# A change to a kernel

A Trainium2 kernel in Tile for eight cores. Each change is traced through the code before it is run; then its result is given, and at the end why.

## The inputs

From the reference program:

~~~python
kernel_name = 'mk_sandwich_d1_jaxref_r4_cc52a4'
_drawn_inputs = setup_float32
def setup_float32(seed: int=0):
    np.random.seed(seed)
    _w = jnp.asarray
    def _L0_attn_setup():
        import jax, jax.numpy as jnp
        import numpy as np
        import math
        D_MODEL = 256
        NUM_HEADS = 16
        key = jax.random.key(0)
        k1, k2, k3 = jax.random.split(key, 3)
        B, S = (2, 512)
        x = jax.random.normal(k1, (B, S, D_MODEL), dtype=jnp.float32)
        W_kqv = jax.random.normal(k2, (D_MODEL, 3 * D_MODEL), dtype=jnp.float32) * (1.0 / math.sqrt(D_MODEL))
        m = jax.random.normal(k3, (NUM_HEADS, 1, 1), dtype=jnp.float32)
        return {'x': x, 'W_kqv': W_kqv, 'm': m}
    _L0_attn_in = _L0_attn_setup()
    def _L0_ffn_setup():
        import jax, jax.numpy as jnp
        import numpy as np
        D_IN, D_HID = (256, 1024)
        def _ternary(key, shape):
            return jax.random.randint(key, shape, -1, 2).astype(jnp.float32)
        def _tlin(x, w, s):
            return jnp.einsum('bsi,oi->bso', x, w) * s
        key = jax.random.key(0)
        ks = jax.random.split(key, 12)
        inv = lambda fan: 1.0 / np.sqrt(fan).astype(np.float32)
        return {'x': jax.random.normal(ks[0], (4, 512, D_IN), dtype=jnp.float32), 'w1_w': _ternary(ks[1], (D_HID, D_IN)), 'w1_s': jax.random.uniform(ks[2], (D_HID,), dtype=jnp.float32) * inv(D_IN), 'w2_w': _ternary(ks[3], (D_HID, D_IN)), 'w2_s': jax.random.uniform(ks[4], (D_HID,), dtype=jnp.float32) * inv(D_IN), 'h1_w': _ternary(ks[5], (D_HID, D_HID)), 'h1_s': jax.random.uniform(ks[6], (D_HID,), dtype=jnp.float32) * inv(D_HID), 'h2_w': _ternary(ks[7], (D_HID, D_HID)), 'h2_s': jax.random.uniform(ks[8], (D_HID,), dtype=jnp.float32) * inv(D_HID), 'w3_w': _ternary(ks[9], (D_IN, D_HID)), 'w3_s': jax.random.uniform(ks[10], (D_IN,), dtype=jnp.float32) * inv(D_HID)}
    _L0_ffn_in = _L0_ffn_setup()
    _d = {'L0_attn_x': _L0_attn_in['x'], 'L0_attn_W_kqv': _L0_attn_in['W_kqv'], 'L0_attn_m': _L0_attn_in['m'], 'L0_ffn_w1_w': _L0_ffn_in['w1_w'], 'L0_ffn_w1_s': _L0_ffn_in['w1_s'], 'L0_ffn_w2_w': _L0_ffn_in['w2_w'], 'L0_ffn_w2_s': _L0_ffn_in['w2_s'], 'L0_ffn_h1_w': _L0_ffn_in['h1_w'], 'L0_ffn_h1_s': _L0_ffn_in['h1_s'], 'L0_ffn_h2_w': _L0_ffn_in['h2_w'], 'L0_ffn_h2_s': _L0_ffn_in['h2_s'], 'L0_ffn_w3_w': _L0_ffn_in['w3_w'], 'L0_ffn_w3_s': _L0_ffn_in['w3_s']}
    _x0 = _d['L0_attn_x']
    _d['L0_attn_x'] = jax.random.normal(jax.random.fold_in(jax.random.key(0), 1), (2, 2048, 256), dtype=_x0.dtype)
    del _x0
    return _d
def setup_float32(seed=0):
    import zlib
    import numpy as np
    out = dict(_drawn_inputs(seed))
    spreads = {}
    factors = {}
    for name, (base, spread) in spreads.items():
        noise = np.random.default_rng([zlib.crc32(name.encode()), seed]).standard_normal(out[name].shape)
        drawn = base * np.exp(spread * noise) if base else spread * noise
        out[name] = jnp.asarray(drawn.astype(out[name].dtype))
    for name, factor in factors.items():
        out[name] = (out[name] * factor).astype(out[name].dtype)
    return out
def setup_inputs():
    return {k: jnp.asarray(v).astype(jnp.bfloat16) for k, v in setup_float32(0).items()}
~~~

## The kernel

This version passes the check below. Parts that the changes do not touch are left out, as marked.

~~~python
import contextlib
import numpy as np
import ml_dtypes
import concourse.bass as bass
from concourse import mybir
BF = mybir.dt.bfloat16
F32 = mybir.dt.float32
I32 = mybir.dt.int32
ALU = mybir.AluOpType
ACT = mybir.ActivationFunctionType
EPS = 1e-5
S = 2048
D = 256
H = 16
HID = 1024
KVW = 784
GRAM_MAX = 3.74
NT = 4
def input_shard_spec():
    return {"L0_attn_x": ("core_a", None, None)}
def _tables():
    bf = ml_dtypes.bfloat16
# ... lines 23 to 50 left out
    def __init__(self, cost, fn, banks=0, gate=None):
        self.cost, self.fn, self.banks, self.gate = cost, fn, banks, gate
class Stream:
    def __init__(self, pieces):
        self.pieces = pieces
        self.ready = 0.0
def kernel(tc, ins, outs):
# ... lines 58 to 72 left out
    PE = mybir.EngineType.PE
    AC = mybir.EngineType.Activation
    DV = mybir.EngineType.DVE
    PL = mybir.EngineType.Pool
    with contextlib.ExitStack() as st:
        const = st.enter_context(tc.sbuf_pool(name="const", bufs=1))
        stat = st.enter_context(tc.sbuf_pool(name="stat", bufs=6))
# ... lines 80 to 86 left out
        def shared(name, mid):
            return const.tile([128, 1024], BF, name=name)[:].rearrange("p (m w) -> p m w", m=mid)
        xk0 = shared("r0", 4)
        xk1 = const.tile([128, 4, D], BF, name="xk1")[:]
        xo = shared("r1", 4)
        own_k = const.tile([128, 128], BF, name="own_k")
        xq = const.tile([128, NT, D], BF, name="xq")
        wsb = const.tile([128, 2, 3 * D], BF, name="wsb")
        ident = const.tile([128, 128], BF, name="ident")
        aug_k = const.tile([128, 512], BF, name="aug_k")
        aug_q = const.tile([128, 512], BF, name="aug_q")
        strip = const.tile([128, 32], BF, name="strip")
        sel = const.tile([128, 3], F32, name="sel")
        mt = const.tile([128, 4], BF, name="mt")
        neg_half = const.tile([128, 4], F32, name="neg_half")
        warm = const.tile([128, 512], BF, name="warm")
        heads = const.tile([128, 128], F32, name="heads")
        causal = const.tile([128, 512], BF, name="causal")
        ones = const.tile([128, 1], F32, name="ones")
        flag = const.tile([1, 1], I32, name="flag")
# ... lines 107 to 133 left out
        def load_t(name, rows, cols):
            w = ins[name]
            t_ = const.tile([128, cols // 128, rows], BF, name=name + "_T")
            nc.sync.dma_start_transpose(out=t_[:], in_=w[:, :])
            return t_
        def load_s(name, rows):
            sb = const.tile([128, rows], BF, name=name + "_b")[:]
            nc.sync.dma_start(out=sb, in_=ins[name][:].unsqueeze(0).broadcast_to([128, rows]))
            return sb
# ... lines 143 to 149 left out
        k512 = const.tile([128, 4], F32, name="k512")
        kcol = const.tile([128, 4, 4], F32, name="kcol")
        kaug = const.tile([128, 4, 128], BF, name="kaug")
        qcol = const.tile([128, 4], F32, name="qcol")
        cneg = const.tile([128, 4], F32, name="cneg")
        qaug = const.tile([128, 4, 512], BF, name="qaug")
        wkp = shared("r2", 2).rearrange("p c (h e) -> p c h e", e=32)
        wqp = const.tile([128, 2, H, 32], BF, name="wqp")
        kv = const.tile([128, 16, KVW], BF, name="kv")
        kvs = const.tile([128, 2, KVW], BF, name="kvs")
        kvr = [const.tile([128, 2, 4, KVW], BF, name=f"kvr{n}") for n in range(2)]
# ... lines 161 to 168 left out
        z01 = const.tile([128, 2048], F32, name="z01")
        h01 = [const.tile([128, 2048], BF, name=f"h{li}_0") for li in range(2)]
        pdall = const.tile([128, 10, 4, 128], BF, name="pdall")
# ... lines 172 to 181 left out
        INF = 1e9
        HOP = 0.15
# ... lines 184 to 188 left out
        def on(eng, after, cost):
            clk[eng] = max(clk[eng], after + HOP) + cost
            return clk[eng]
        def at(t, fn):
            events.append((t, len(events), fn))
        def rstd_of(mv, n):
            r = stat.tile([128, 4], F32, name="rstd")
            nc.vector.tensor_scalar(out=r[:, 0:n], in0=mv, scalar1=EPS, scalar2=None, op0=ALU.add)
            nc.gpsimd.tensor_tensor(out=r[:, 0:n], in0=r[:, 0:n], in1=neg_half[:, 0:n], op=ALU.pow)
            return r
        srcs = {0: (xk0, (0, 1, 2, 3)), 1: (xk1, (0, 1, 2, 3)), "o": (xo, (2, 3)), "q": (xq, (1, 2, 3))}
        xh, mvs, rs = {}, {}, {}
        def ln_stats(n, j):
            src, js = srcs[n]
            if j == js[0]:
                mvs[n] = stat.tile([128, 4, 2], F32, name="mv")
            bs = stat.tile([128, 6], F32, name="bs")
            nc.vector.bn_stats(out=bs[:], in_=src[:, j, :])
            nc.vector.bn_aggr(out=mvs[n][:, j - js[0], :], in_=bs[:])
            return 0.42
        def ln_rstd(n):
            js = srcs[n][1]
            rs[n] = rstd_of(mvs[n][:, 0 : len(js), 1], len(js))
            t = on("pool", clk["dve"] + 0.07, 0.98)
            if n != 0:
                at(t, lambda: ln_norm(n))
            return 0.07
        def ln_norm(n):
            src, js = srcs[n]
            xh[n] = work.tile([128, 4, D], BF, name="xh")
            for k, j in enumerate(js):
                nc.vector.tensor_scalar(
                    out=xh[n][:, k, :], in0=src[:, j, :], scalar1=mvs[n][:, k, 0:1], scalar2=rs[n][:, k : k + 1],
                    op0=ALU.subtract, op1=ALU.mult,
                )
            when["xh", n] = on("dve", 0.0, 0.257 * len(js))
        qa, xt = {}, {}
        def evac(eng, done, cost):
            t = on(eng, done, cost)
            bank_free.append(t + HOP)
            return t
        def tr_piece(n, done):
            m = len(srcs[n][1])
            pst = ps_m.tile([128, 2, 512], BF, name="ps")
            xt[n] = shared("r3", 2) if n == 0 else const.tile([128, 2, 128 * m], BF, name=f"xt_{n}")[:]
            for lo in range(0, m, 2):
                hi = min(lo + 2, m)
                for j in range(lo, hi):
                    for c in range(2):
                        nc.tensor.transpose(
                            pst[:, c, 128 * j : 128 * (j + 1)], xh[n][:, j, 128 * c : 128 * (c + 1)], ident[:]
                        )
                part = slice(128 * lo, 128 * hi)
                nc.vector.tensor_copy(out=xt[n][:, :, part], in_=pst[:, :, part])
            proj.ready = evac("dve", done, 0.5)
            if n == 0:
# ... lines 245 to 249 left out
        def q_piece(t, done):
            ps = ps_m.tile([128, 4, 128], F32, name="ps")
            qa[t] = const.tile([128, 4, 128], BF, name=f"qa{t}")
            for g in range(4):
                for c in range(2):
                    if t == 0:
                        xv = xt[0].rearrange("p c (r i) -> p c r i", i=4)
                        rhs = xv[:, c, :, bass.ds(pid_t, 1)].rearrange("p r o -> p (r o)")
                    else:
                        rhs = xt["q"][:, c, 128 * (t - 1) : 128 * t]
                    nc.tensor.matmul(
# ... lines 261 to 266 left out
        def k_piece(n, g, done):
            ps = ps_m.tile([128, 4, 128], F32, name="ps")
            for c in range(2):
                nc.tensor.matmul(
                    ps[:], lhsT=wkp[:, c, 4 * g : 4 * g + 4, :], rhs=xt[n][:, c, :], start=(c == 0), stop=(c == 1)
                )
            nc.vector.scalar_tensor_tensor(
                out=ka[:, 4 * n : 4 * n + 4, g, :], in0=ps[:], scalar=kcol[:, n, g : g + 1],
                in1=aug_k[:].rearrange("p (k c) -> p k c", k=4), op0=ALU.add, op1=ALU.add,
            )
            when["k", n, g] = evac("dve", done, 0.66)
        def v_piece(n, jj, done):
            ps = ps_m.tile([128, 2, D], F32, name="ps")
            for u in range(2):
                j = 2 * jj + u
                for c in range(2):
                    nc.tensor.matmul(
                        ps[:, u, :], lhsT=xt[n][:, c, 128 * j : 128 * (j + 1)], rhs=wsb[:, c, 512:768],
                        start=(c == 0), stop=(c == 1),
                    )
            j0 = 4 * n + 2 * jj
            nc.scalar.copy(out=va[:, j0 : j0 + 2, :, 0:16], in_=ps[:].rearrange("p u (h e) -> p u h e", e=16))
            when["v", n, jj] = evac("act", done, 0.48)
        def own_k_piece(n, done):
            ps = ps_m.tile([128, 4, 128], F32, name="ps")
            for g in range(4):
                for c in range(2):
                    nc.tensor.matmul(
                        ps[:, g, :], lhsT=wkp[:, c, 4 * g : 4 * g + 4, :], rhs=xt["o"][:, c, 128 * (n - 2) : 128 * (n - 1)],
                        start=(c == 0), stop=(c == 1),
                    )
            nc.vector.scalar_tensor_tensor(
                out=kas[:, n - 2], in0=ps[:], scalar=k512[:, n : n + 1], in1=kaug[:], op0=ALU.add, op1=ALU.add
            )
            evac("dve", done, 0.66)
        def own_v_piece(n, done):
            ps = ps_m.tile([128, D], F32, name="ps")
# ... lines 304 to 339 left out
        while p_ < len(banks):
            n = 3 if len(units) % 2 == 0 else 2
            unit = [b for b in banks[p_ : p_ + n] if b[0] == banks[p_][0]]
            units.append(unit)
            p_ += len(unit)
        NU = len(units)
        sps, pts, otile, attn = {}, {}, {}, {}
        WIN, ENOUGH, SLOW = 3.413, 3060, 1.625
        cols = {-1: ENOUGH}
        dense = [0]
        QUOTA = 2000
        def window():
            return int((clk["pe"] + 8.6) / WIN)
        def fast():
            return cols.get(window() - 1, 0) >= ENOUGH
        def pe_time(start, cost, n):
            clk["pe"] = start
            while cost > 1e-9:
                k = window()
                room = WIN * (k + 1) - 8.6 - clk["pe"] + 1e-6
                slow = 1.0 if fast() else SLOW
                part = min(cost, room / slow)
                cols[k] = cols.get(k, 0) + n * part / cost
                n -= n * part / cost
                cost -= part
                clk["pe"] += part * slow
            cols[window()] = cols.get(window(), 0) + n
        def lagging():
            k = window()
            gone = (clk["pe"] + 8.6 - WIN * k) / WIN
            return cols.get(k, 0) < (ENOUGH + 300) * gone
        def emit_qk(u):
            n = 3 if u % 2 == 0 else 2
            ps = ps_s.tile([128, n, 512], F32, name=f"s{n}")
            sps[u] = ps
            for kk in range(4):
                for b, (t, s, h) in enumerate(units[u]):
                    g, a = h // 4, h % 4
                    lo = 32 * kk if s == t else 0
                    nc.tensor.matmul(
                        ps[:, b, 128 * kk + lo : 128 * kk + 128],
                        lhsT=ka[32 * a : 32 * a + 21, 4 * s + kk, g, :],
                        rhs=qa[t][32 * a : 32 * a + 21, g, lo:128],
                        start=True, stop=True,
                    )
        def strided(base, dims):
            return bass.AP(tensor=base.tensor, offset=base.offset, ap=[base.ap[0]] + dims)
        def emit_exp(u):
            n = 3 if u % 2 == 0 else 2
            ps = sps.pop(u)
            diag = [b for b, (t, s, h) in enumerate(units[u]) if s == t]
            full = [b for b, (t, s, h) in enumerate(units[u]) if s != t]
            src = {}
            if diag:
                d0, d1 = diag[0], diag[-1] + 1
                nd = d1 - d0
                base = ps[:, d0, 0:32]
                strips = strided(base, [[512, nd], [160, 4], [1, 32]])
                mk = strip[:].unsqueeze(1).unsqueeze(1).broadcast_to([128, nd, 4, 32])
                nc.vector.tensor_tensor(out=strips, in0=strips, in1=mk, op=ALU.add)
                pd = pdiag[n, (u // 2) % 2]
                for b in diag:
                    src[b] = pd
            if full:
                f0, f1 = full[0], full[-1] + 1
                pt = ppool.tile([128, n, 4, 128], BF, name=f"pt{n}")
                for b in full:
                    src[b] = pt
                nc.scalar.activation(
                    out=pt[:, f0:f1].rearrange("p a k q -> p a (k q)"), in_=ps[:, f0:f1, :], func=ACT.Exp
                )
            if diag:
                for kk in range(4):
                    lo = 32 * kk
                    nc.scalar.activation(
                        out=pd[:, d0:d1, kk, lo:128], in_=ps[:, d0:d1, 128 * kk + lo : 128 * kk + 128], func=ACT.Exp
                    )
            pts[u] = src
        def emit_pv(u):
            src = pts.pop(u)
            for b, (t, s, h) in enumerate(units[u]):
                first = s == 0 and h == 0
                if first:
                    otile[t] = ps_o.tile([128, H, 17], F32, name="o")
                for kk in range(4):
                    nc.tensor.matmul(
                        otile[t][:, h, :], lhsT=src[b][:, b, kk, :], rhs=va[:, 4 * s + kk, h, :],
                        start=(first and kk == 0), stop=(s == t and kk == 3), skip_group_check=True,
                    )
                if s == t and h == H - 1:
                    o = otile[t]
                    rec = stat.tile([128, H], F32, name="rec")
                    nc.vector.reciprocal(rec[:], o[:, :, 16])
                    at = work.tile([128, H, 16], F32, name="at")
                    nc.vector.tensor_tensor(
                        out=at[:], in0=o[:, :, 0:16], in1=rec[:].unsqueeze(2).broadcast_to([128, H, 16]), op=ALU.mult
                    )
                    attn[t] = at
        gram = {}
        def gram_rows():
            ps = ps_m.tile([128, 4, 128], F32, name="ps")
            for j in range(4):
                for c in range(2):
                    w = wsb[:, c, 128 * j : 128 * (j + 1)]
                    nc.tensor.matmul(ps[:, j, :], lhsT=w, rhs=w, start=(c == 0), stop=(c == 1))
            ab = work.tile([128, 4, 128], F32, name="th")
            nc.scalar.activation(out=ab[:], in_=ps[:], func=ACT.Abs)
            gram["abs"] = ab
        def gram_check():
            ab = gram["abs"]
            nc.gpsimd.tensor_tensor(
                out=ab[:], in0=ab[:], in1=heads[:].unsqueeze(1).broadcast_to([128, 4, 128]), op=ALU.mult
            )
            rows = stat.tile([128, 4], F32, name="rows")
            nc.vector.tensor_reduce(out=rows[:], in_=ab[:], axis=mybir.AxisListType.X, op=ALU.add)
            nc.vector.tensor_scalar(out=rows[:], in0=rows[:], scalar1=GRAM_MAX, scalar2=None, op0=ALU.is_le)
            gram["rows"] = rows
        def gram_flag(done):
            ps = ps_m.tile([128, 512], F32, name="ps")
            for j in range(4):
                nc.tensor.matmul(
                    ps[0:1, 0:1], lhsT=ones[:], rhs=gram["rows"][:, j : j + 1], start=(j == 0), stop=(j == 3)
                )
            nc.vector.tensor_scalar(out=flag[:], in0=ps[0:1, 0:1], scalar1=511.5, scalar2=None, op0=ALU.is_lt)
            evac("dve", done, 0.1)
        def slow_ln(src):
            mv = stat.tile([128, 4, 2], F32, name="mv")
            for j in range(4):
                bs = stat.tile([128, 6], F32, name="bs")
                nc.vector.bn_stats(out=bs[:], in_=src[:, j, :])
                nc.vector.bn_aggr(out=mv[:, j, :], in_=bs[:])
            r = rstd_of(mv[:, :, 1], 4)
            hat = work.tile([128, 4, D], BF, name="xh")
            pst = ps_m.tile([128, 2, 512], BF, name="ps")
            for j in range(4):
                nc.vector.tensor_scalar(
                    out=hat[:, j, :], in0=src[:, j, :], scalar1=mv[:, j, 0:1], scalar2=r[:, j : j + 1],
                    op0=ALU.subtract, op1=ALU.mult,
                )
                for c in range(2):
                    nc.tensor.transpose(
                        pst[:, c, 128 * j : 128 * (j + 1)], hat[:, j, 128 * c : 128 * (c + 1)], ident[:]
                    )
            xts = slow["xts"]
            nc.vector.tensor_copy(out=xts, in_=pst[:])
            return xts
        slow = {}
        def max_pass(chunks):
            ks = h01[0][:].rearrange("p (g k) -> p g k", g=4)
            qs = h01[1][:].rearrange("p (t g r) -> p t g r", t=4, g=4)
            mx = slow["mx"]
            if chunks[0] == 0:
                nc.vector.memset(mx, -3.0e38)
                xts = slow_ln(xq)
                for t in range(4):
                    ps = ps_m.tile([128, 4, 128], F32, name="ps")
                    for g in range(4):
                        for c in range(2):
                            nc.tensor.matmul(
                                ps[:, g, :], lhsT=wqp[:, c, 4 * g : 4 * g + 4, :],
                                rhs=xts[:, c, 128 * t : 128 * (t + 1)], start=(c == 0), stop=(c == 1),
                            )
                    nc.vector.tensor_tensor(
                        out=qs[:, t], in0=ps[:], in1=qaug[:, :, 128 * t : 128 * (t + 1)], op=ALU.add
                    )
            for n in chunks:
                xs = slow["xs"]
                nc.gpsimd.dma_start(out=xs, in_=x[0, 512 * n : 512 * (n + 1), :].rearrange("(j p) d -> p j d", p=128))
                xts = slow_ln(xs)
                for g in range(4):
                    ps = ps_m.tile([128, 512], F32, name="ps")
                    for c in range(2):
                        nc.tensor.matmul(
                            ps[:], lhsT=wkp[:, c, 4 * g : 4 * g + 4, :], rhs=xts[:, c, :], start=(c == 0), stop=(c == 1)
                        )
                    nc.vector.scalar_tensor_tensor(
                        out=ks[:, g, :], in0=ps[:], scalar=kcol[:, n, g : g + 1], in1=aug_k[:],
                        op0=ALU.add, op1=ALU.add,
                    )
                for t in range(n, 4):
                    for h0, nh in ((0, 3), (3, 2), (5, 3), (8, 2), (10, 3), (13, 2), (15, 1)):
                        w = 2 if nh == 2 else 3
                        ps = ps_s.tile([128, w, 512], F32, name=f"s{w}")
                        for b in range(nh):
                            g, a = (h0 + b) // 4, (h0 + b) % 4
                            nc.tensor.matmul(
                                ps[:, b, :], lhsT=qs[32 * a : 32 * a + 21, t, g, :],
                                rhs=ks[32 * a : 32 * a + 21, g, :], start=True, stop=True,
                            )
                        if t == n:
                            nc.vector.tensor_tensor(
                                out=ps[:, 0:nh, :], in0=ps[:, 0:nh, :],
                                in1=causal[:].unsqueeze(1).broadcast_to([128, nh, 512]), op=ALU.add,
                            )
                        nc.vector.tensor_reduce(
                            out=mx[:, t, n, h0 : h0 + nh], in_=ps[:, 0:nh, :], axis=mybir.AxisListType.X, op=ALU.max
                        )
        def max_apply():
            mx, m2 = slow["mx"], slow["m2"]
            top = slow["top"]
            nc.vector.tensor_reduce(
                out=top, in_=mx.rearrange("p t n h -> p t h n"), axis=mybir.AxisListType.X, op=ALU.max
            )
            nc.vector.memset(m2, 0.0)
            for t in range(4):
                nc.vector.tensor_scalar(
                    out=m2.rearrange("p g (a e) -> p g a e", e=32)[:, :, :, 20],
                    in0=top[:, t, :].rearrange("p (g a) -> p g a", a=4), scalar1=-1.0, scalar2=None, op0=ALU.mult,
                )
                ps = ps_m.tile([128, 4, 128], F32, name="ps")
                for g in range(4):
                    nc.tensor.matmul(ps[:, g, :], lhsT=m2[:, g, :], rhs=ident[:], start=True, stop=True)
                dst = qa[0][:] if t == 0 else qaug[:, :, 128 * t : 128 * (t + 1)]
                nc.vector.tensor_tensor(out=dst, in0=dst, in1=ps[:], op=ALU.add)
        def guard(done):
            slow["mx"] = z01[:, 0:256].rearrange("p (t n h) -> p t n h", t=4, n=4)
            slow["top"] = z01[:, 256:320].rearrange("p (t h) -> p t h", t=4)
            slow["m2"] = z01[:, 320:576].bitcast(BF).rearrange("p (g c) -> p g c", g=4)
            slow["xs"] = z01[:, 576:1088].bitcast(BF).rearrange("p (j d) -> p j d", j=4)
            slow["xts"] = z01[:, 1088:1600].bitcast(BF).rearrange("p (c k) -> p c k", c=2)
            unsafe = nc.values_load(flag[:], min_val=0, max_val=1)
            for part in range(2):
                with tc.If(unsafe > 0):
                    max_pass((0,) if part == 0 else (1, 2, 3))
                    if part:
                        max_apply()
            t = max(clk.values())
            when["q", 0] = t
        def small_ln(src, out_tile, after, cont):
            mv = stat.tile([128, 2], F32, name="mv1")
            bs = stat.tile([128, 6], F32, name="bs1")
            nc.vector.bn_stats(out=bs[:], in_=src)
            nc.vector.bn_aggr(out=mv[:], in_=bs[:])
            r = rstd_of(mv[:, 1:2], 1)
            t = on("pool", on("dve", after, 0.55), 0.54)
            def norm():
                nc.vector.tensor_scalar(
                    out=out_tile[:], in0=src, scalar1=mv[:, 0:1], scalar2=r[:, 0:1], op0=ALU.subtract, op1=ALU.mult
                )
                cont(on("dve", t, 0.3))
            at(t, norm)
        def ffn_pre(t, hold, after, cont):
            x1 = const.tile([128, D], F32, name=f"x1_{t}")
            xhat = const.tile([128, D], BF, name=f"xf_{t}")
            hold["x1", t], hold["xh", t] = x1, xhat
            def second(t1):
                nc.vector.tensor_tensor(out=x1[:], in0=x1[:], in1=xq[:, t, :], op=ALU.add)
                small_ln(x1[:], xhat, on("dve", t1 - HOP, 0.28), cont)
            small_ln(attn[t][:].rearrange("p h e -> p (h e)"), x1, after, second)
        def finish(t, po, x1, after, cont):
            l2 = work.tile([128, D], F32, name="l2")
            def send(t1):
                nc.vector.tensor_tensor(out=mines[t][:], in0=l2[:], in1=x1[:], op=ALU.add)
                cont(on("dve", t1 - HOP, 0.28))
                cc, sem = ccs[0], ccs[0].sems[t]
                inc = cc.remote_dma_broadcast_einops(everys[t], mines[t][:], remote_sem=sem, repeat="R p f -> S p R f")
                cc.wait_inc(sem, inc, acquire=[everys[t]])
                dst = out[:, :, :].rearrange("b (t r i) d -> t b r i d", t=NT, r=128, i=4)[t]
                for b in range(2):
                    (nc.sync, nc.scalar)[b if t == NT - 1 else 0].dma_start(out=dst[b], in_=everys[t][:, 4 * b : 4 * b + 4, :])
            small_ln(po, l2, after, send)
        def ffn_tr(tiles, hold, pst):
            w = 128 * len(tiles)
            for k, t in enumerate(tiles):
                for c in range(2):
                    nc.tensor.transpose(
                        pst[:, c, 128 * k : 128 * (k + 1)], hold["xh", t][:, 128 * c : 128 * (c + 1)], ident[:]
                    )
            xt1 = const.tile([128, 2, w], BF, name=f"xt1_{tiles[0]}")
            nc.vector.tensor_copy(out=xt1[:], in_=pst)
            hold["xt"] = xt1
            for li in range(2):
                if tiles[0] == 0:
                    hold[f"h{li}"] = h01[li][:].rearrange("p (m w) -> p m w", w=w)
                else:
                    hold[f"h{li}"] = shared({2: ("r0", "r2"), 3: ("r1", "r3")}[tiles[0]][li], 8)
            hold["h2"] = hold["h0"]
        def glu(pa, pb, dst, w, done, cont):
            th = work.tile([128, 512], F32, name="th")
            tv = th[:].rearrange("p (u w) -> p u w", w=w)
            nc.scalar.activation(out=tv, in_=pa, func=ACT.Tanh, scale=0.5)
            t = on("act", done, 0.48)
            def mul():
                nc.vector.scalar_tensor_tensor(out=tv, in0=tv, scalar=1.0, in1=pa, op0=ALU.add, op1=ALU.mult)
                nc.vector.scalar_tensor_tensor(out=dst, in0=tv, scalar=0.5, in1=pb, op0=ALU.mult, op1=ALU.mult)
                cont(on("dve", t, 1.35))
            at(t, mul)
        def ffn_stream(tiles, windows):
            hold = {}
            s = Stream([])
            s.ready = INF
            w = 128 * len(tiles)
            per = 512 // w
            mmc = w / 128 * 0.067
            def ready_at(t):
                s.ready = t + HOP
            def tr(done):
                ffn_tr(tiles, hold, ps_m.tile([128, 2, w], BF, name="ps")[:])
                ready_at(evac("dve", done, 0.35))
            def l0(q, which, done):
                wt = (w1t, w2t)[which]
                p = ps_m.tile([128, per, w], F32, name="ps")
                hold["p", which] = p
                for u in range(per):
                    mm = per * q + u
                    for c in range(2):
                        nc.tensor.matmul(
                            p[:, u, :], lhsT=wt[:, c, 128 * mm : 128 * (mm + 1)], rhs=hold["xt"][:, c, :],
                            start=(c == 0), stop=(c == 1),
                        )
                if which:
                    def after(t):
                        bank_free.extend([t + HOP] * 2)
                        if q == 8 // per - 1:
                            ready_at(t)
                    if q == 8 // per - 1:
                        s.ready = INF
                    glu(hold["p", 0][:], p[:], hold["h0"][:, per * q : per * (q + 1), :], w, done, after)
            def hidden(li, mm, done):
                if mm % per == 0:
                    hold["pp"] = ps_m.tile([128, per, w], F32, name="ps")
                if mm == 0:
                    if tiles[0] == 0:
                        hold["z", li] = z01[:].rearrange("p (m w) -> p m w", w=w)
                    else:
                        hold["z", li] = zpool.tile([128, 8, w], F32, name=f"z_{tiles[0]}")[:]
                pp = hold["pp"]
                for c in range(8):
                    nc.tensor.matmul(
                        pp[:, mm % per, :], lhsT=(h1t, h2t)[li][:, c, 128 * mm : 128 * (mm + 1)],
                        rhs=hold[f"h{li}"][:, c, :], start=(c == 0), stop=(c == 7),
                    )
                if mm % per == per - 1:
                    nc.vector.tensor_copy(out=hold["z", li][:, mm - per + 1 : mm + 1, :], in_=pp[:])
                    t = evac("dve", done, 0.66)
                    if mm == 7:
                        s.ready = INF
                        win = windows[li] if nxt["qk"] < NU else {"n": 1, "fns": []}
                        win["fns"].append((lambda: gelu(li), w / 128 * 0.9, s))
                        if len(win["fns"]) == win["n"]:
                            at(t + HOP, lambda: flush_window(win))
            def gelu(li):
                for hf in range(2):
                    nc.scalar.activation(
                        out=hold[f"h{li + 1}"][:, 4 * hf : 4 * hf + 4, :],
                        in_=hold["z", li][:, 4 * hf : 4 * hf + 4, :], func=ACT.Gelu,
                    )
            def last(k, done):
                po = ps_m.tile([128, D], F32, name="ps")
                for c in range(8):
                    nc.tensor.matmul(
                        po[:], lhsT=hold["h2"][:, c, 128 * k : 128 * (k + 1)], rhs=w3t[:, c, :],
                        start=(c == 0), stop=(c == 7),
                    )
                finish(tiles[k], po[:], hold["x1", tiles[k]], done, lambda t: bank_free.append(t + HOP))
            ps = s.pieces
            ps.append(Piece(0.067 * 2 * len(tiles), tr, 1))
            for q in range(8 // per):
                ps.append(Piece(2 * per * mmc, lambda d, q=q: l0(q, 0, d), 1, gate=("f", "w2")))
                ps.append(Piece(2 * per * mmc, lambda d, q=q: l0(q, 1, d), 1))
            for li in range(2):
                for mm in range(8):
                    ps.append(
                        Piece(8 * mmc, lambda d, li=li, mm=mm: hidden(li, mm, d), int(mm % per == 0),
                              gate=("f", "h12"[0] + "12"[li]))
                    )
            for k in range(len(tiles)):
                ps.append(Piece(8 * 0.131, lambda d, k=k: last(k, d), 1, gate=("f", "w3")))
            left = [len(tiles)]
            def pre_done(t):
                left[0] -= 1
                if not left[0]:
                    ready_at(t)
            for t in tiles:
                ffn_pre(t, hold, ends[t], pre_done)
            return s
        def flush_window(win):
            t0 = clk["act"] + (0.0 if over else 1.283)
            for fn, cost, s in win["fns"]:
                fn()
                t0 += cost
                s.ready = t0 + HOP
            win["fns"].clear()
            if nxt["qk"] < NU:
                t0 += 1.283
            else:
                over.append(1)
            clk["act"] = t0
        mines = [const.tile([128, D], BF, name=f"mine{t}") for t in range(NT)]
        everys = [
            kvr[t // 3][:, :, :, D * (t % 3) : D * (t % 3) + D].rearrange("p b r f -> p (b r) f") for t in range(NT)
        ]
        ccs = []
        over = []
        exp_done, ends = {}, {}
        nxt = {"qk": 0, "pv": 0}
        def gate_time(p):
            return 0.0 if p.gate is None else when.get(p.gate, INF)
        def piece_ready(s):
            p = s.pieces[0]
            r = max(s.ready, gate_time(p))
            if p.banks:
                r = max(r, min(bank_free) if bank_free else INF)
            return r
        def take(s):
            p = s.pieces.pop(0)
            start = max(clk["pe"], s.ready) + (0.11 if last_op[0] != "fill" else 0.0)
            last_op[0] = "fill"
            if p.banks:
                bank_free.sort()
                start = max(start, bank_free.pop(0))
            pe_time(start, p.cost, p.cost * 1940)
            dense[0] += p.cost * 1940
            p.fn(clk["pe"])
        def qk_ready():
            u = nxt["qk"]
            if u >= NU or u - nxt["pv"] > 2:
                return INF
            r = exp_done.get(u - 2, 0.0)
            for t, s, h in units[u]:
                r = max(r, when.get(("q", t), INF), when.get(("k", s, h // 4), INF))
            return r
        def pv_ready():
            u = nxt["pv"]
            if u >= nxt["qk"]:
                return INF
            r = exp_done[u]
            for t, s, h in units[u]:
                r = max(r, when.get(("v", s, 0), INF), when.get(("v", s, 1), INF))
                if s == 0 and h == 0 and t > 0:
                    r = max(r, out_free[t - 1] + HOP)
            return r
        def do_qk():
# ... lines 773 to 782 left out
            if diag:
                t = on("dve", t, 0.13 * n + 0.08)
            exp_done[u] = on("act", t, 0.2 + 0.268 * n if diag else 0.05 + 0.427 * n) + HOP
            emit_exp(u)
        def do_pv():
            u = nxt["pv"]
            nxt["pv"] += 1
            clk["pe"] += 0.05 + 0.1 * len(units[u]) + (0.11 if last_op[0] == "qk" else 0.0)
            pe_time(clk["pe"], 0.0, 68 * len(units[u]))
            last_op[0] = "fill"
            emit_pv(u)
            for t in range(NT):
                if u == unit_of(t):
                    ends[t] = out_free[t] = on("dve", clk["pe"], 0.55)
                    tile_done(t)
        out_free = {}
        last_op = [""]
        def tile_done(t):
            if t == 1:
                streams.append(ffn_stream([0, 1], [win_a, win_b]))
            elif t == 2:
                coll = tc.collective(replica_groups=groups, shared_outs=[r_[:] for r_ in kvr[0:2]], sems=NT)
                ccs.append(st.enter_context(coll))
                streams.append(ffn_stream([2], [win_b, win_c]))
            elif t == 3:
                for win in (win_a, win_b, win_c):
                    if win["fns"]:
                        at(0.0, lambda win=win: flush_window(win))
                streams.insert(0, last_stream())
        def unit_of(t):
            idx = max(i for i, b in enumerate(banks) if b[0] == t)
            return next(k for k, un in enumerate(units) if banks[idx] in un)
# ... lines 815 to 831 left out
        def keep_warm(k):
            ps = ps_m.tile([128, 512], F32, name="ps")
            pe_time(clk["pe"], 0.264 * k, 512 * k)
            for _ in range(k):
                nc.tensor.matmul(ps[:], lhsT=warm[:, 0:128], rhs=warm[:], start=True, stop=True)
        def run(until):
            while not until():
# ... lines 839 to 856 left out
                if gap > 0.2 and bank_free and bank_free[0] <= clk["pe"]:
                    keep_warm(int(gap / (0.27 if fast() else 0.43)) + 1)
                clk["pe"] = max(clk["pe"] + 0.01, min(times))
        win_a = {"n": 1, "fns": []}
        win_b = {"n": 2, "fns": []}
        win_c = {"n": 1, "fns": []}
        def fold(eng, wt, name, lo, hi):
            def fn():
                sb = sc[name]
                eng.tensor_tensor(
                    out=wt[:, lo:hi, :], in0=wt[:, lo:hi, :],
                    in1=sb.unsqueeze(1).broadcast_to([128, hi - lo, sb.shape[1]]), op=ALU.mult,
                )
                return (hi - lo) * sb.shape[1] * (0.00058 if eng is nc.vector else 0.00202)
            return fn
        def last_stream():
# ... lines 873 to 877 left out
            def tr(done):
                ffn_tr([t], hold, ps_m.tile([128, 2, 128], BF, name="ps")[:])
                s.ready = evac("dve", done, 0.35) + HOP
                hold["p"] = [
                    ps_s.tile([128, 2, 4, 128], F32, name="s2"), ps_s.tile([128, 3, 4, 128], F32, name="s3")
                ]
# ... lines 884 to 897 left out
            def hidden(li, ch, mm, done):
                if ch == 0 and mm == 0:
                    n = 2 + li
                    hold["pp"] = ps_s.tile([128, n, 4, 128], F32, name=f"s{n}")
# ... lines 902 to 909 left out
                    def act():
                        nc.scalar.activation(
                            out=hold[f"h{li + 1}"][:, mm - 3 : mm + 1, :], in_=pp, func=ACT.Gelu
                        )
                        over.append(1)
                        when[key(li + 1, mm // 4)] = on("act", done, 0.45) + HOP
# ... lines 916 to 918 left out
            def last(ch, done):
                if ch == 0:
                    hold["po"] = ps_s.tile([128, 2, 4, 128], F32, name="s2")
                po = hold["po"][:, 0].rearrange("p a b -> p (a b)")[:, 0:D]
                for c in range(4 * ch, 4 * ch + 4):
                    nc.tensor.matmul(po, lhsT=hold["h2"][:, c, :], rhs=w3t[:, c, :], start=(c == 0), stop=(c == 7))
                if ch:
                    finish(t, po, hold["x1", t], done, lambda t_: None)
# ... lines 927 to 937 left out
            def pre_done(t_):
                s.ready = t_ + HOP
            ffn_pre(t, hold, ends[t], pre_done)
            return s
        wps = ps_s.tile([128, 3, 512], F32, name="s3")
# ... lines 943 to 962 left out
        def make_kaug():
            for g in range(4):
                nc.vector.tensor_scalar(
                    out=kaug[:, g, :], in0=own_k[:], scalar1=cneg[:, g : g + 1], scalar2=None, op0=ALU.add
                )
            return 0.5
# ... lines 969 to 976 left out
        for c in range(8):
            bg["dve"].append((27.0, fold(nc.vector, h1t, "h1", c, c + 1), ("f", "h1") if c == 7 else None))
        for c in range(8):
            bg["pool"].append((36.0, fold(nc.gpsimd, h2t, "h2", c, c + 1), ("f", "h2") if c == 7 else None))
        for c in range(8):
            bg["pool"].append((36.0, fold(nc.gpsimd, w3t, "w3", c, c + 1), ("f", "w3") if c == 7 else None))
        proj = Stream([])
        def chunk(n):
            kp = [Piece(0.53, lambda d, g=g: k_piece(n, g, d), 1) for g in range(4)]
            vp = [Piece(0.53, lambda d, jj=jj: v_piece(n, jj, d), 1) for jj in range(2)]
            return [kp[0], kp[1], vp[0], vp[1], kp[2], kp[3]]
# ... lines 988 to 1004 left out
~~~

## The check

Each version is built for the chip and then run in the instruction-level simulator with its race detector on. The run must end, and the outputs must be finite and agree with the reference within bounds. A version can fail by a data race, a semaphore race, a deadlock, NaN or inf, wrong values, a read of memory that it has not written, or a refusal by the build. The simulator fills memory that was never written with NaN and refuses most reads of bytes that still belong to an earlier tile. Tile gives a tile its slot at its first write; tiles of one tag take their slots in the order in which the code first writes them, while other ready work may be reordered; a deadlock over slots is found when the kernel is built.

## Change 1, to the kernel above

~~~diff
--- before.py
+++ after.py
@@ -558,10 +558,10 @@
             slow["xs"] = z01[:, 576:1088].bitcast(BF).rearrange("p (j d) -> p j d", j=4)
             slow["xts"] = z01[:, 1088:1600].bitcast(BF).rearrange("p (c k) -> p c k", c=2)
             unsafe = nc.values_load(flag[:], min_val=0, max_val=1)
-            for part in range(2):
+            for part in range(4):
                 with tc.If(unsafe > 0):
-                    max_pass((0,) if part == 0 else (1, 2, 3))
-                    if part:
+                    max_pass((part,))
+                    if part == 3:
                         max_apply()
             t = max(clk.values())
             when["q", 0] = t
~~~

### Trace

1. The diff has one hunk, in `guard`.
 - `for part in range(2):` becomes `range(4)`: four `tc.If(unsafe > 0)` blocks instead of two.
 - `max_pass((0,) if part == 0 else (1, 2, 3))` becomes `max_pass((part,))`: chunks reach `max_pass` one per block.
 - `if part:` becomes `if part == 3:`: this places `max_apply()`. Touched through the calls: `z01` views (`mx`, `top`, `m2`, `xs`, `xts`), `h01[0]`, `h01[1]`, tags `ps`, `s2`, `s3`, `xh`, `mv`, `bs`, `rstd`, and `qa[0]`, `qaug`. No shape or operand is new.

2. Are the same calls made? Before: block 0 runs chunk 0, block 1 runs chunks 1, 2, 3 then `max_apply`. After: chunks 0, 1, 2, 3 in blocks 0 to 3, and `max_apply` follows chunk 3 in the last block. With the old condition `if part:` it would have run three times and added the maximum thrice; `part == 3` gives once. The traced instruction sequence of the bodies is identical; only the block boundaries move.

3. Does the initialisation run once? `if chunks[0] == 0:` holds for `(0,)` alone, and fails for `(1,)`, `(2,)`, `(3,)`. So `nc.vector.memset(mx, -3.0e38)` and the `qs` fill happen in block 0 only. Previously `(1, 2, 3)` also failed the test. A second memset, which would wipe chunk maxima, does not arise.

4. What must survive a boundary? `mx` is `z01[:, 0:256]`, and `qs` is `h01[1]`; both are `const` tiles, not tiles made inside a block. Chunk n writes `mx[:, t, n, h0 : h0 + nh]` for t from n to 3: first trip n=0 writes t=0..3, n=2 writes t=2,3, last n=3 writes t=3 only. Entries with t < n keep -3.0e38 from block 0. `top` reduces over n at the end. Complete.

5. Can rewritten buffers collide across the new boundaries? Chunk 2's `nc.gpsimd.dma_start(out=xs, ...)` overwrites `z01` columns 576 to 1088, which chunk 1's `bn_stats` and subtraction read on VectorE. The Trainium skill states that program order on separate engines gives no ordering, so a dependency is required. It is a write-after-read on the same `z01` tile, which Tile records from accesses; the DMA read by `slow_ln` likewise gets its completion wait. `ks` in `h01[0]` and `xts` have the same pattern, VectorE writing and TensorE reading. Block 0 to block 1 carried these edges too, besides those of `qs` and `mx`. The new boundaries 1-2 and 2-3 carry no kind of edge that block 0 to block 1 did not carry.

6. Do tiles leak across a boundary? In each chunk `slow_ln` makes one `mv`, four `bs`, one `rstd`, one `xh`, one `ps`; then four `ps` for the keys. All are read inside the same call. Score tiles: seven groups per t, four `s3` and three `s2`. Chunk 0: 16 and 12; chunk 1: 12 and 9; chunk 2: 8 and 6; chunk 3: 4 and 3. Each is consumed by its `tensor_reduce` before the call returns. No tile lives over a boundary.

7. Can slots deadlock at a new boundary? Tiles of a tag are first written in code order and that order is unchanged. A block between others opens with `mv`, `bs`, `xh`, `ps`, whose preceding holders are tiles of the previous chunk, finished within that block. Entry into block 0 meets the outside holders exactly as before.

8. What happens on the skipped path? `flag` is written by `is_lt` 511.5, so it is 1 only when some of the 512 gram rows exceed 3.74. The weights have scale 1/16 over 256 rows, so a diagonal is near 1, and fifteen off-diagonal magnitudes near 0.05 add about 0.75, if `heads` masks by head; its fill is left out. The blocks are then likely skipped, and no read inside them executes. `unsafe` is loaded once, before all four comparisons, and nothing rewrites it. Four skips cost branches.

9. Does the schedule model shift? `t = max(clk.values())` and `when["q", 0] = t` are outside the loop, and nothing in `guard` charges the clock, so the emitted code after the guard keeps its order.

10. Space, operands and banks are unchanged. The riskiest access is the reload of `xs` by chunks 2 and 3, now across a block boundary; the tracked write-after-read on `z01` closes it. A residual doubt is how the builder treats four conditional blocks rather than two. The forecast is a pass.

Verdict before the run: it passes the check (chance of passing: 91 in 100).

### Result

The version passed the check.

## Why change 1 passed

A near version deadlocked:

~~~text
concourse.bass_interp.DeadlockException: Deadlock detected!
Tile mv_368 (needed by I-366, BassTileConditionalBlock from kernel.py::561) is waiting for a slot of tag 'mv' (without tag= or offset=, a tile's tag is its name) of pool 'stat' (bufs=6); only 2 of that tag's slots are held (by mv_279, mv_348), but this control-flow block can't start until as many are free as its body uses.
If the tiles on a line above must be live at the same time, raise bufs= for their tag or give some of them another tag.
Core 0, ins I-990, InstBNStats from kernel.py::206 deadlocked waiting for instruction I-366, BassTileConditionalBlock from kernel.py::561 to start in instruction I-990
[cut]
~~~

From that version to this one:

~~~diff
--- before.py
+++ after.py
@@ -559,7 +559,9 @@
             slow["xts"] = z01[:, 1088:1600].bitcast(BF).rearrange("p (c k) -> p c k", c=2)
             unsafe = nc.values_load(flag[:], min_val=0, max_val=1)
-            with tc.If(unsafe > 0):
-                max_pass((0, 1, 2, 3))
-                max_apply()
+            for part in range(4):
+                with tc.If(unsafe > 0):
+                    max_pass((part,))
+                    if part == 3:
+                        max_apply()
             t = max(clk.values())
             when["q", 0] = t
~~~

The place where it could most easily have broken is the entry to each `tc.If(unsafe > 0)`. The near version's message gives the rule: a control-flow block cannot start until as many slots of a tag are free as its body uses.

`slow_ln` makes one `mv` per call. `max_pass` calls it once per chunk on `xs`, and once more on `xq` when `chunks[0] == 0`. The near version's single block with `max_pass((0, 1, 2, 3))` therefore needs 5 `mv` slots. Its message shows `bufs=6` with 2 held by `mv_279` and `mv_348`, so 4 were free. 5 exceeds 4, and I-366 never starts. The two held tiles are likely layer-norm statistics whose readers come after the block; the message does not name those readers.

`for part in range(4)` with `max_pass((part,))` asks for 2 slots in the first block and 1 in each later one. The kernel before the change asked for 2 and then 3, so the split lowers the need. The same holds for `rstd`: 5 in the near version, at most 2 here.

The values hold because `mx` and `qs` lie in `const` tiles, the memset runs only for chunk 0, and `if part == 3:` applies the maximum once.

On a chip. No chip run of this version is shown, and a pass in the simulator leaves that open.

The trace in hindsight. The forecast was right, but the trace missed the slot count that decides it. Steps 2 to 4 settle the values.

Step 6 is false in "In each chunk `slow_ln` makes one `mv`, four `bs`, one `rstd`, one `xh`, one `ps`": chunk 0 calls it twice, giving 2, 8, 2, 2 and 2, plus four `ps` for queries besides the four for keys.

Step 7 is incomplete in "whose preceding holders are tiles of the previous chunk": the near run shows `mv_279` and `mv_348` held while the only block waits, so holders from outside can count too, at a later block as well if they are still unread there. It tested write order, not a block's whole need.

Step 8's skipping rested on left-out `heads`. The result settles step 10's doubt about four blocks.

To carry over. When work is split or merged across `tc.If` blocks, count for each pool tag the slots that one block's body uses, which is the tiles it makes but no more than `bufs` (the first block here makes 8 `bs` tiles with `bufs=6` and passes), and compare with `bufs` less the slots held by tiles made before the block and still to be read.
